# A change to a kernel

A Trainium2 kernel in raw Bass for eight cores. Each change is traced through the code before it is run; then its result is given, and at the end why.

## The inputs

From the reference program:

~~~python
kernel_name = 'mk_xattn_seq_d1_seqx_r4_fb2be4'
~~~

The reference program's inputs, by name, type and shape, before any split over the cores:

~~~text
x: float32 [64, 256, 320]
ctx_2048: float32 [64, 120, 512]
L0_xattn_to_q_w: float32 [320, 320]
L0_xattn_to_k_w: float32 [512, 320]
L0_xattn_to_v_w: float32 [512, 320]
L0_xattn_to_k_object_w: float32 [512, 320]
L0_xattn_to_v_object_w: float32 [512, 320]
L0_xattn_to_k_others_w: float32 [512, 320]
L0_xattn_to_v_others_w: float32 [512, 320]
L0_xattn_to_k_ip_w: float32 [512, 320]
L0_xattn_to_v_ip_w: float32 [512, 320]
L0_xattn_to_out_w: float32 [320, 320]
L0_xattn_to_out_b: float32 [320]
~~~

## The kernel

This version passes the check below. Parts that the changes do not touch are left out, as marked.

~~~python
import concourse.bass as bass
from concourse import mybir
from contextlib import ExitStack
F32 = mybir.dt.float32
F32R = mybir.dt.float32r
BF16 = mybir.dt.bfloat16
ALU = mybir.AluOpType
ACT = mybir.ActivationFunctionType
AX = mybir.AxisListType
NCORES = 8
ALL, S, C = 64, 256, 320
B = ALL // NCORES
CTX, NKEY = 512, 120
HEADS, HD = 20, 16
SEG = [(0, 77), (77, 4), (81, 4), (85, 35)]
NSEG = len(SEG)
SCALE = HD ** -0.5
P = 128
G = 5
NC = 3
SLOTS = 8 * NC
PARTS = 3
QPART = [0, 0, 0, 1, 1, 2]
KPART = [0, 1, 2, 0, 1, 0]
KEY_ROWS = ((0, 1, 2), (3, 4, 5))
NROW = HD * len(QPART)
SHIFT = PARTS * NSEG
PAIRS = HEADS // 2
KC = CTX // P
TXT, IPS = B * SEG[0][1], B * SEG[3][1]
SMALL = B * SEG[1][1]
HALF = B // 2
SMALLS = -1
KTILES = [(c, 0, HALF, 0) for c in range(NC)] + [(c, 0, B, 3) for c in range(NC)] + [(0, 0, B, SMALLS)] + [(c, HALF, HALF, 0) for c in range(NC)]
NKT = len(KTILES)
KT_SMALL = KTILES.index((0, 0, B, SMALLS))
KFIRST = KT_SMALL + 1
KBANK = (0, 1, 2, 3, 0, 1, 2, 3, 2, 3)
def k_bank_before(t):
    return max((u for u in range(t) if KBANK[u] == KBANK[t]), default=-1)
def tiles_of(first, count):
    return [(at, min(first + count - at, P)) for at in range(first, first + count, P)]
VTILES = [(0, *t) for t in tiles_of(0, TXT)] + [(3, *t) for t in tiles_of(0, IPS)] + [(SMALLS, 0, 2 * SMALL)]
NVT = len(VTILES)
VB, NV = 2, 3
TOK_A, TOK_B, WK_TXT, WQ, TOK_IP, WK_IP, WK_OBJ, WK_OTH, WV_IP, WV_TXT, WV_OBJ, WV_OTH, WO = range(13)
SPLITS = (WK_TXT, TOK_A, TOK_IP, WK_IP, WQ, TOK_B, WV_TXT, WV_IP, WO)
LATE_SPLITS = SPLITS[7:]
def split_number(item):
    return SPLITS.index(item) + 1
LOADS = (-374, -11, 218, 348, 429, 605, 868, 977)
INPUTS = (-151, 24, 340, 553, 732, 906, 1073, 1255)
QUERIES = (141, 262, 438, 610, 794, 992, 1168, 1342)
KEYS = (155, 176, 348, 551, 727, 926, 1099, 1268)
MAXIMUMS = (244, 416, 593, 778, 973, 1145, 1318, 1502)
SOFTMAX = (490, 673, 851, 1046, 1204, 1375, 1558, 1738)
SUMS = (703, 867, 1065, 1229, 1399, 1590, 1751, 1946)
WEIGHTS = (905, 1079, 1248, 1435, 1615, 1781, 1958, 2124)
OUTPUTS = (1246, 1510, 1635, 1809, 2002, 2116, 2323, 2681)
RESIDUALS = (594, 1035, 1453, 1605, 1726, 1903, 2047, 2156)
def at(origin, *steps):
    return tuple(tuple(t + step for t in origin) for step in steps)
X_LOAD = at(LOADS, 0)
X_AT = at(INPUTS, 0)
X_LOW = at(INPUTS, 26)
Q_AT = at(QUERIES, 0, 27, 43)
Q_HIGH = at(QUERIES, 17, 37, 69)
Q_LEFT = at(QUERIES, 11, 54, 87)
Q_MID = at(QUERIES, 58, 81, 87)
Q_LOW = at(QUERIES, 89, 96, 103)
Q_LOAD = at(QUERIES, -29, -26, -17)
K_LOAD = at(KEYS, 0, 18)
MAX_AT = at(MAXIMUMS, 0, 26, 54, 75, 93)
MAXIMA = at(MAXIMUMS, 35, 64, 78, 111, 113)
MAX_HIGH = at(MAXIMUMS, 137)
MAX_LEFT = at(MAXIMUMS, 142)
MAX_MID = at(MAXIMUMS, 147)
MAX_LOW = at(MAXIMUMS, 150)
MT_AT = at(MAXIMUMS, 162)
MT_COPY = at(MAXIMUMS, 178)
M_LOAD = at(MAXIMUMS, 111)
SCORES = at(SOFTMAX, 0, 11, 45, 46, 70, 85, 98, 115, 138, 144)
EXPS = at(SOFTMAX, 19, 41, 68, 70, 90, 92, 109, 130, 150, 169)
DENS = at(SUMS, 0)
DEN_COPY = at(SUMS, 31)
INVERT = at(SUMS, 75)
INV_HIGH = at(SUMS, 82)
INV_LEFT = at(SUMS, 73)
INV_MID = at(SUMS, 117)
INV_LOW = at(SUMS, 101)
INV_STACK = at(SUMS, 20, 46, 59)
NORMS = at(WEIGHTS, 0, 6, 33, 53, 67, 76, 109, 116, 129, 135)
NORMALISE = at(WEIGHTS, 35, 58, 71, 83, 103, 111, 134, 138, 176, 179)
V_LOAD = at(WEIGHTS, -223)
V_FILL = at(WEIGHTS, -68)
ATTENDS = at(WEIGHTS, 119, 187, 223)
T_COPY = at(WEIGHTS, 128, 209, 260)
T_LOW = at(WEIGHTS, 154, 213, 244)
BIAS_AT = at(OUTPUTS, -58)
O_AT = at(OUTPUTS, 0, 51)
FINISH = at(OUTPUTS, 35, 85)
OUT_STORE = at(OUTPUTS, 4)
RES_LOAD = at(RESIDUALS, 0)
WO_LOAD = -2857
SPLIT_AT = (315, 350)
K_AT = (-1087, -344, -73)
KEY_HIGH = (-1194, 141, 334)
KEY_REST = (-1190, 145, 338)
KEY_MID = (-833, 238, 490)
KEY_LOW = (-829, 242, 494)
V_AT = (-948, -493, -438, -152, 311, 329, 344, 353, 550)
V_PAD = (-1213, -833, -537, 5, 351, 358, 401, 443, 554)
V_STORE = (-580, -316, -25, 216, 362, 408, 500, 589, 604)
BEGIN, END = -2877, 2806
CHUNKS = ((0, 8), (8, 16), (16, HEADS))
def due(times, now):
    for x, row in enumerate(times):
        for b in range(B):
            if row[b] == now:
                yield b, x
def once(times, now):
    return [x for x, t in enumerate(times) if t == now]
def turns(**times):
    order = sorted((row[b], name, b, x) for name, step in times.items() for b in range(B) for x, row in enumerate(step))
    order = [(name, b, x) for _, name, b, x in order]
    return dict(zip(order[1:], order))
def slot(n):
    g, j = divmod(n, 4)
    return 3 * (4 * (g % 2) + j) + g // 2
def cross_attention(nc, source, out):
    x_t, k_shift = source["x_t"], source["k_shift"]
    v_rows = {s: nc.dram_tensor(f"v_rows{s}", [B, n, C], F32, kind="Internal").ap() for s, n in ((0, SEG[0][1]), (SMALLS, 2 * SEG[1][1]), (3, SEG[3][1]))}
    ctx = ExitStack()
    with ctx:
        def sb(name, shape, dt):
            return ctx.enter_context(nc.sbuf_tensor(name, shape, dt))
        def split_in_place(stack, name, shape):
            with nc.sbuf_tensor(f"{name}_land", shape, F32) as land:
                pass
            return land, stack.enter_context(nc.sbuf_tensor(f"{name}_lo", shape, F32R))
        def ps(name, shape, dt):
            return ctx.enter_context(nc.psum_tensor(name, shape, dt))
        def sem(name):
            return ctx.enter_context(nc.semaphore(name))
        def ring(name, n):
            return [sem(f"{name}{i}") for i in range(n)]
        R, HB, PB = 3, 2, 3
        wq_hi = sb("wq_hi", [P, NC, NC * P], F32R)
        wq_land, wq_lo = split_in_place(ctx, "wq", [P, NC, NC * P])
        wo_hi = sb("wo_hi", [P, NC, C], F32R)
        wo_land, wo_lo = split_in_place(ctx, "wo", [P, NC, C])
        bias_sb = sb("bias_sb", [P, C], F32)
        den_sb = sb("den_sb", [NKEY, G, 32], F32)
        bcast_sb = sb("bcast_sb", [NROW, 8, NKEY], BF16)
        ident = sb("ident_sb", [P, P], BF16)
        halves = sb("halves", [P, 2], F32)
        x_sb = sb("x_sb", [P, 2, NC, S], F32)
        x_hi = sb("x_hi", [P, NC, S], F32R)
        x_lo = sb("x_lo", [P, NC - 1, S], F32R)
        q_part = sb("q_part", [P, PARTS, NC, S], BF16)
        q_rest = sb("q_rest", [P, NC, S], F32)
        q_stack = sb("q_stack", [NROW + SHIFT, R, SLOTS, S], BF16)
        k_blk = sb("k_blk", [P, PARTS, B, NC, NKEY], BF16)
        k_stack = sb("k_stack", [NROW + SHIFT, R, SLOTS, NKEY], BF16)
        m_sb = sb("m_sb", [P, R, 2, NC, NSEG, 8], F32)
        m_rest = sb("m_rest", [P, 2 * NC, NSEG * 8], F32)
        m_part = sb("m_part", [P, 2 * NC, PARTS, NSEG * 8], BF16)
        m_t = sb("m_t", [SHIFT * 8, NC, S], BF16)
        with ExitStack() as early:
            def esb(name, shape, dt):
                return early.enter_context(nc.sbuf_tensor(name, shape, dt))
            wk_hi = esb("wk_hi", [P, KC, NC * P], F32R)
            wk_land, wk_lo = split_in_place(early, "wk", [P, KC, NC * P])
            rest = esb("rest", [P, 2, 512], F32)
            small_k = esb("small_k", [2 * SMALL, NC * P], F32)
            small_order = esb("small_order", [2 * SMALL, 2 * SMALL], F32)
            esb("early_end", [P, 640], F32)
            ip_hi = esb("ip_hi", [P, KC, IPS], F32R)
            ip_land, ip_lo = split_in_place(early, "ip", [P, KC, IPS])
            txt_hi = esb("txt_hi", [P, KC, TXT], F32R)
            txt_land, txt_lo = split_in_place(early, "txt", [P, KC, TXT])
            wip_hi = esb("wip_hi", [P, KC, NC * P], F32R)
            wip_land, wip_lo = split_in_place(early, "wip", [P, KC, NC * P])
            wv_hi = esb("wv_hi", [P, KC, C], F32R)
            wv_land, wv_lo = split_in_place(early, "wv", [P, KC, C])
            obj_land = esb("obj_land", [P, KC, NC * P], F32)
            oth_land = esb("oth_land", [P, KC, NC * P], F32)
            small_tok = esb("small_tok", [P, KC, 2 * SMALL], F32)
            v_raw = esb("v_raw", [P, NV, C], F32)
        p_sb = sb("p_sb", [NKEY, PB, HEADS, S], F32)
        v_land = sb("v_land", [NKEY, C], F32)
        v_sb = sb("v_sb", [NKEY, HB, HEADS, 32], F32)
        xres = sb("xres", [P, HB, 2, C], F32)
        den = sb("den", [P, S], F32)
        inv = sb("inv", [P, S], F32)
        inv_rest = sb("inv_rest", [P, S], F32)
        inv_part = sb("inv_part", [P, PARTS, S], BF16)
        inv_stack = sb("inv_stack", [NROW, HB, 4, S], BF16)
        t_raw = sb("t_raw", [P, S], F32)
        att_hi = sb("att_hi", [P, HB, NC, S], F32R)
        att_lo = sb("att_lo", [P, HB, NC, S], F32R)
        a_ps = ps("a_ps", [P, 2, 512], F32)
        b_ps = ps("b_ps", [P, 2, 2, S], F32)
        r_ps = ps("r_ps", [P, 2, 2, S], F32)
        q_ps = ps("q_ps", [P, 512], F32)
        t_ps = ps("t_ps", [P, 512], F32)
        k_ps = [a_ps[:, 0, :], a_ps[:, 1, :]] + [b_ps[:, i, :, :].rearrange("p a q -> p (a q)") for i in range(2)]
        v_ps = [r_ps[:, i, :, :].rearrange("p a q -> p (a q)") for i in range(2)]
        consts_in = sem("consts_in")
        bias_in = sem("bias_in")
        raw_in = ring("raw_in", WO + 1)
        raw_high, raw_low, proj_low = sem("raw_high"), sem("raw_low"), sem("proj_low")
        small_in = sem("small_in")
        k_proj, k_hi, k_rest, k_mid, k_lo = (sem(n) for n in ("k_proj", "k_hi", "k_rest", "k_mid", "k_lo"))
        small_proj, small_copied = sem("small_proj"), sem("small_copied")
        v_proj, v_cast = sem("v_proj"), sem("v_cast")
        v_out = ring("v_out", NV)
        shift_in = sem("shift_in")
        zeroed = sem("zeroed")
        x_in = ring("x_in", 2)
        k_in, xres_in = ring("k_in", R), ring("xres_in", HB)
        v_in, v_clear, v_filled = sem("v_in"), sem("v_clear"), sem("v_filled")
        x_high = sem("x_high")
        x_low = sem("x_low")
        q_in, m_in = ring("q_in", R), ring("m_in", R)
        stored = ring("stored", HB)
        q_done = sem("q_done")
        q_hi, q_mid = sem("q_hi"), sem("q_mid")
# ... lines 229 to 250 left out
        biased = sem("biased")
        out_done = sem("out_done")
        block = ctx.enter_context(nc.Block())
        def raw_ready(eng, item):
            eng.wait_ge(raw_in[item], 16)
        def v_stores(i, v):
            return sum(32 if VTILES[t][0] == SMALLS else 16 for t in range(i, v, NV))
        def context_done(eng):
            eng.wait_ge(v_proj, NVT)
            for i in range(NV):
                eng.wait_ge(v_out[i], v_stores(i, NVT))
        q_turn = turns(project=Q_AT, turn=MT_AT, out=O_AT)
        t_turn = turns(sums=DENS, attend=ATTENDS)
        def mt_bank():
            return q_ps[0:SHIFT * 8, 0:NC * S // 2].bitcast(BF16).rearrange("p (c q) -> p c q", c=NC)
        def out_bank(b, half):
            return a_ps[:, half, :] if b == B - 1 else q_ps
        def norm_bank(n):
            return r_ps[0:NKEY, n % 2, :, :]
        def score_bank(n):
            return b_ps[0:NKEY, n % 2, :, :]
        def q_bank(b, c):
            return (q_ps, t_ps, r_ps[:, 0, :, :].rearrange("p a q -> p (a q)"))[c] if b == 0 else q_ps
        def run(early, step):
            early()
            for now in range(BEGIN, END):
                step(now)
        def splits(now):
            return [LATE_SPLITS[x] for x in once(SPLIT_AT, now)]
        def k_view(part, t):
            c, b0, nb, s = KTILES[t]
            if s == SMALLS:
                at, n = SEG[1]
                return k_blk[:, part, :, :, at:at + 2 * n].rearrange("p b c n -> p c b n")
            at, n = SEG[s]
            return k_blk[:, part, b0:b0 + nb, c, at:at + n]
        def k_result(t):
            c, b0, nb, s = KTILES[t]
            if s == SMALLS:
                return k_ps[KBANK[t]][:, 0:NC * 2 * SMALL].rearrange("p (c b n) -> p c b n", c=NC, b=B)
            return k_ps[KBANK[t]][:, 0:nb * SEG[s][1]].rearrange("p (b n) -> p b n", b=nb)
        def k_left(t):
            c, b0, nb, s = KTILES[t]
            if s == SMALLS:
                return rest[:, t % 2, 0:NC * 2 * SMALL].rearrange("p (c b n) -> p c b n", c=NC, b=B)
            return rest[:, t % 2, 0:nb * SEG[s][1]].rearrange("p (b n) -> p b n", b=nb)
        HALVES = {TOK_A: slice(0, TXT // 2), TOK_B: slice(TXT // 2, TXT)}
        def raw_view(item):
            if item in HALVES:
                return txt_land[:, :, HALVES[item]]
            tensor, n = {
                WQ: (wq_land, NC * P), TOK_IP: (ip_land, IPS), WK_IP: (wip_land, NC * P), WK_TXT: (wk_land, NC * P),
                WK_OBJ: (obj_land, NC * P), WK_OTH: (oth_land, NC * P), WV_IP: (wip_land, C), WV_TXT: (wv_land, C),
                WV_OBJ: (obj_land, C), WV_OTH: (oth_land, C), WO: (wo_land, C),
            }[item]
            return tensor[:, :, 0:n]
        def high_view(item):
            if item in HALVES:
                return txt_hi[:, :, HALVES[item]]
            return {
                WQ: wq_hi[:, :, :], WO: wo_hi[:, :, :], TOK_IP: ip_hi[:, :, :], WK_IP: wip_hi[:, :, :], WK_TXT: wk_hi[:, :, :],
                WV_IP: wip_hi[:, :, 0:C], WV_TXT: wv_hi[:, :, :],
            }[item]
        def low_view(item):
            if item in HALVES:
                return txt_lo[:, :, HALVES[item]]
            return {
                WQ: wq_lo[:, :, :], WO: wo_lo[:, :, :], TOK_IP: ip_lo[:, :, :], WK_IP: wip_lo[:, :, :], WK_TXT: wk_lo[:, :, :],
                WV_IP: wip_lo[:, :, 0:C], WV_TXT: wv_lo[:, :, :],
            }[item]
        A_BANKS = [((0, 0), (0, 1)), ((0, 2), (0, 3)), ((1, 0), (1, 1)), ((1, 2), (1, 3)), ((0, 4), (1, 4))]
        sources = {
            WQ: source["wq"], TOK_IP: source["ctx_ip"], WK_IP: source["wk3"], TOK_A: source["ctx_txt"][:, 0:TXT // 2],
            TOK_B: source["ctx_txt"][:, TXT // 2:TXT], WK_TXT: source["wk0"], WK_OBJ: source["wk1"], WK_OTH: source["wk2"],
            WV_IP: source["wv3"], WV_TXT: source["wv0"], WV_OBJ: source["wv1"], WV_OTH: source["wv2"], WO: source["wo"],
        }
        @block.sync
        def _(sp):
            def load_x(b):
                if b >= 2:
                    sp.wait_ge(x_low, 2 * (b - 1))
                sp.dma_start(x_sb[:, b % 2, :, :], x_t[b:b + 1, :, :, :].rearrange("o p c q -> (o p) c q")).then_inc(x_in[b % 2], 16)
            def load_raw(item):
                sp.dma_start(raw_view(item), sources[item].rearrange("(k p) n -> p k n", p=P)).then_inc(raw_in[item], 16)
            def early():
                for item in (WK_TXT, TOK_A, TOK_IP, WK_IP):
                    load_raw(item)
                load_x(0)
                load_raw(WQ)
                sp.dma_start(small_tok[:, :, :], source["ctx_small"].rearrange("(k p) n -> p k n", p=P)).then_inc(small_in, 16)
                sp.dma_start(small_order[:, :], source["small_order"]).then_inc(small_in, 16)
                for item in (WK_OBJ, WK_OTH, TOK_B, WV_TXT):
                    load_raw(item)
                for name, dst in (("ident", ident), ("e_den", den_sb), ("e_bcast", bcast_sb), ("wo_rows", halves)):
                    sp.dma_start(dst[:], source[name]).then_inc(consts_in, 16)
                load_x(1)
                for part in range(PARTS):
                    stack_queries(0, part)
                first_keys()
                load_value_weights()
                for i in range(R):
                    sp.dma_start(k_stack[NROW:, i, :, :], k_shift).then_inc(shift_in, 16)
                load_x(2)
            def load_value_weights():
                sp.wait_ge(k_proj, KT_SMALL)
                sp.wait_ge(small_proj, 1)
                for item in (WV_IP, WV_OBJ, WV_OTH):
                    load_raw(item)
            def first_keys():
                for row, part_done in ((0, k_hi), (3, k_hi), (1, k_mid), (2, k_lo)):
                    sp.wait_ge(part_done, KFIRST)
                    sp.dma_start(k_stack[row:NROW:len(KPART), 0, :, :], k_blk[:, KPART[row], 0, :, :]).then_inc(k_in[0], 16)
            def next_x(b, _):
                if b > 2:
                    load_x(b)
            def stack_keys(b, half):
                i = b % R
                if b >= R and half == 0:
                    sp.wait_ge(b_done, PAIRS * (b - R + 1))
                sp.wait_ge(k_lo, KFIRST if b < HALF else NKT)
                for row in KEY_ROWS[half]:
                    sp.dma_start(k_stack[row:NROW:len(KPART), i, :, :], k_blk[:, KPART[row], b, :, :]).then_inc(k_in[i], 16)
            def next_keys(b, half):
                if b > 0:
                    stack_keys(b, half)
            def stack_queries(b, part):
                i = b % R
                if b >= R and part == 0:
                    sp.wait_ge(b_done, PAIRS * (b - R + 1))
                sp.wait_ge((q_hi, q_mid, q_lo)[part], 3 * b + 3)
                for row in [r for r in range(len(QPART)) if QPART[r] == part]:
                    sp.dma_start(q_stack[row:NROW:len(QPART), i, :, :], q_part[:, part, :, :]).then_inc(q_in[i], 16)
            def next_queries(b, part):
                if b > 0:
                    stack_queries(b, part)
            def stack_maxima(b, _):
                i = b % R
                sp.wait_ge(mt_copied, b + 1)
                for c in range(NC):
                    sp.dma_start(q_stack[NROW:, i, c:SLOTS:NC, :], m_t[:, c, :]).then_inc(m_in[i], 16)
            def stack_inverses(b, part):
                i = b % HB
                if b >= HB and part == 0:
                    sp.wait_ge(r_done, PAIRS * (b - HB + 1))
                sp.wait_ge((i_hi, i_mid, i_lo)[part], b + 1)
                sp.dma_start(inv_stack[32 * part:32 * part + 32, i, :, :], inv_part[:, part, :]).then_inc(inv_in[i], 16)
            def load_values(b, _):
                if b == 0:
                    context_done(sp)
                else:
                    sp.wait_ge(v_filled, b)
                for s, rows in v_rows.items():
                    at, n = SEG[1][0] if s == SMALLS else SEG[s][0], rows.shape[1]
                    sp.dma_start(v_land[at:at + n, :], rows[b:b + 1, :, :].rearrange("o n d -> (o n) d")).then_inc(v_in, 16)
            def load_output_weights():
                load_raw(WO)
                sp.dma_start(bias_sb[:, :], source["bias"]).then_inc(bias_in, 16)
            def load_residual(b, _):
                i = b % HB
                if b >= HB:
                    sp.wait_ge(stored[i], 16 * (b // HB))
                sp.dma_start(xres[:, i, :, :], source["x"][b:b + 1, :, :].rearrange("o (p h) c -> (o p) h c", h=2)).then_inc(xres_in[i], 16)
            def store_result(b, _):
                i = b % HB
                sp.wait_ge(out_done, 2 * b + 2)
                sp.dma_start(out[b:b + 1, :, :].rearrange("o (p h) c -> (o p) h c", h=2), xres[:, i, :, :]).then_inc(stored[i], 16)
            def iteration(now):
                steps = [
                    (X_LOAD, next_x),
                    (INV_STACK, stack_inverses),
                    (Q_LOAD, next_queries),
                    (K_LOAD, next_keys),
                    (V_LOAD, load_values),
                    (M_LOAD, stack_maxima),
                    (RES_LOAD, load_residual),
                    (OUT_STORE, store_result),
                ]
                for times, step in steps:
                    for b, x in due(times, now):
                        step(b, x)
                if now == WO_LOAD:
                    load_output_weights()
            run(early, iteration)
            for i in range(HB):
                sp.wait_ge(stored[i], 16 * len(range(i, B, HB)))
        NCONST = 16 * 4
        @block.tensor
        def _(pe):
            def q_bank_free(name, b, x):
                before, b, x = q_turn.get((name, b, x), (None, 0, 0))
                if before == "project":
                    pe.wait_ge(q_hi, 3 * b + x + 1)
                elif before == "turn":
                    pe.wait_ge(mt_copied, b + 1)
                elif before == "out":
                    pe.wait_ge(out_done, 2 * b + x + 1)
            def t_bank_free(name, b, x):
                before, b, x = t_turn.get((name, b, x), (None, 0, 0))
                if before == "sums":
                    pe.wait_ge(d_copied, b + 1)
                elif before == "attend":
                    pe.wait_ge(t_copied, 3 * b + x + 1)
            def project_q(b, c):
                if c == 0:
                    pe.wait_ge(raw_low, split_number(WQ))
                    pe.wait_ge(x_low, 2 * b + 2)
                if b > 0:
                    q_bank_free("project", b, c)
                col = slice(c * P, (c + 1) * P)
                q = q_bank(b, c)[:, 0:S]
                for k in range(NC):
                    nc.tensor.matmul(q, wq_hi[:, k, col], x_hi[:, k, :], start=(k == 0), stop=False)
                    if k < NC - 1:
                        nc.tensor.matmul(q, wq_hi[:, k, col], x_lo[:, k, :], start=False, stop=False)
                for k in range(NC):
                    last = nc.tensor.matmul(q, wq_lo[:, k, col], x_hi[:, k, :], start=False, stop=(k == NC - 1))
                last.then_inc(q_done, 1)
            def next_q(b, c):
                if b > 0:
                    project_q(b, c)
            def scores_for_max(b, a):
                i = b % R
                if a == 0:
                    pe.wait_ge(q_in[i], 16 * len(QPART) * (b // R + 1))
                    pe.wait_ge(k_in[i], 16 * len(KPART) * (b // R + 1))
                    if b == 0:
                        pe.wait_ge(k_rest, KT_SMALL)
                if a > 0 or b > 0:
                    pe.wait_ge(max_done, 5 * b + a)
                for bank, (half, g) in enumerate(A_BANKS[a]):
                    for j in range(4):
                        at = slot(4 * g + j)
                        last = nc.tensor.matmul(a_ps[:, bank, j * NKEY:(j + 1) * NKEY],
                                                q_stack[0:NROW, i, at, half * P:(half + 1) * P],
                                                k_stack[0:NROW, i, at, :], start=True, stop=True)
                last.then_inc(a_done, 1)
            def transpose_max(b, _):
                pe.wait_ge(m_lo, b + 1)
                if b == 0:
                    pe.wait_ge(consts_in, NCONST)
                q_bank_free("turn", b, 0)
                for c in range(NC):
                    for half in range(2):
                        last = nc.tensor.transpose(mt_bank()[:, c, half * P:(half + 1) * P],
                                                   m_part[:, NC * half + c, :, :].rearrange("p a s -> p (a s)"), ident[:, :])
                last.then_inc(mt_done, 1)
            def scores(b, u):
                i, n = b % R, PAIRS * b + u
                if u == 0:
                    pe.wait_ge(shift_in, 16 * R)
                    if b == 0:
                        pe.wait_ge(k_rest, NKT)
                    pe.wait_ge(m_in[i], 48 * (b // R + 1))
                if n >= 2:
                    pe.wait_ge(exp_done, n - 1)
                for h in range(2):
                    at = slot(2 * u + h)
                    last = nc.tensor.matmul(score_bank(n)[:, h, :], k_stack[:, i, at, :], q_stack[:, i, at, :], start=True, stop=True)
                last.then_inc(b_done, 1)
            def reciprocals(b, u):
                i, n = b % HB, PAIRS * b + u
                if u == 0:
                    pe.wait_ge(inv_in[i], 16 * PARTS * (b // HB + 1))
                if n >= 2:
                    pe.wait_ge(p_done, n - 1)
                r = norm_bank(n)
                for h in range(2):
                    g, j = divmod(2 * u + h, 4)
                    last = nc.tensor.matmul(r[:, h, :], bcast_sb[:, 4 * (g // 4) + j, :], inv_stack[:, i, g % 4, :], start=True, stop=True)
                last.then_inc(r_done, 1)
            def denominators(b, _):
                pe.wait_ge(exp_done, PAIRS * (b + 1))
                t_bank_free("sums", b, 0)
                for n in range(HEADS):
                    g, j = divmod(n, 4)
                    last = nc.tensor.matmul(t_ps[32 * j:32 * j + 32, 0:S], den_sb[:, g, :], p_sb[:, b % PB, n, :],
                                            start=(g == 0), stop=(g == G - 1), tile_position=(0, 32 * j), skip_group_check=True)
                last.then_inc(d_done, 1)
            def attend(b, c):
                i = b % HB
                first, end = CHUNKS[c]
                pe.wait_ge(p_done, PAIRS * b + end // 2)
                if c == 0:
                    pe.wait_ge(v_filled, b + 1)
                t_bank_free("attend", b, c)
                for n in range(first, end):
                    g, j = divmod(n, 4)
                    last = nc.tensor.matmul(t_ps[32 * j:32 * j + 32, 0:S], v_sb[:, i, n, :], p_sb[:, b % PB, n, :],
                                            start=(g % 2 == 0), stop=(g % 2 == 1 or g == G - 1), tile_position=(0, 32 * j), skip_group_check=True)
                last.then_inc(v_done, 1)
            def project_out(b, half):
# ... lines 542 to 556 left out
            def iteration(now):
                steps = [
                    (NORMS, reciprocals),
                    (SCORES, scores),
                    (Q_AT, next_q),
                    (ATTENDS, attend),
                    (MT_AT, transpose_max),
                    (O_AT, project_out),
                    (MAX_AT, scores_for_max),
                    (DENS, denominators),
                ]
                for times, step in steps:
                    for b, x in due(times, now):
                        step(b, x)
                for x in once(K_AT, now):
                    k_tile(KFIRST + x)
                for v in once(V_AT, now):
                    v_tile(v)
            def product(out, left, right, done, lows_ready):
                terms = ((0, 0), (0, 1), (1, 0))
                for at, (x, y) in enumerate(terms):
                    if at == 1:
                        pe.wait_ge(raw_low, lows_ready)
                    for k in range(KC):
                        last = nc.tensor.matmul(out, left[x](k), right[y](k),
                                                start=(k == 0 and at == 0), stop=(k == KC - 1 and at == len(terms) - 1))
                last.then_inc(done, 1)
            def small_keys():
                pe.wait_ge(small_in, 32)
                pe.wait_ge(q_hi, 2)
                raw_ready(pe, WK_OBJ)
                raw_ready(pe, WK_OTH)
                for k in range(KC):
                    for item, row in ((WK_OBJ, 0), (WK_OTH, SMALL)):
                        last = nc.tensor.matmul(t_ps[row:row + SMALL, 0:NC * P], small_tok[:, k, row:row + SMALL], raw_view(item)[:, k, :],
                                                start=(k == 0), stop=(k == KC - 1), tile_position=(0, row), skip_group_check=True)
                last.then_inc(small_proj, 1)
# ... lines 594 to 601 left out
                    last.then_inc(k_proj, 1)
                    return
                ready = split_number(TOK_B if b0 > 0 else TOK_A if s == 0 else WK_IP)
                pe.wait_ge(raw_high, ready)
                n = SEG[s][1]
                weight = (wk_hi, wk_lo) if s == 0 else (wip_hi, wip_lo)
                src = (txt_hi, txt_lo) if s == 0 else (ip_hi, ip_lo)
                product(k_ps[KBANK[t]][:, 0:nb * n], [lambda k, x=x: x[:, k, c * P:(c + 1) * P] for x in weight],
                        [lambda k, x=x: x[:, k, b0 * n:(b0 + nb) * n] for x in src], k_proj, ready)
            def v_tile(v):
                s, at, n = VTILES[v]
                if v >= VB:
                    pe.wait_ge(v_cast, v - VB + 1)
                out = v_ps[v % VB]
                if s == SMALLS:
                    for k in range(KC):
                        for item, row in ((WV_OBJ, 0), (WV_OTH, SMALL)):
                            raw_ready(pe, item)
                            last = nc.tensor.matmul(out[row:row + SMALL, 0:C], small_tok[:, k, row:row + SMALL], raw_view(item)[:, k, :],
                                                    start=(k == 0), stop=(k == KC - 1), tile_position=(0, row), skip_group_check=True)
                    last.then_inc(v_proj, 1)
                    return
                if v == 0:
                    pe.wait_ge(q_hi, NC)
                ready = split_number(WV_TXT if s == 0 else WV_IP)
                pe.wait_ge(raw_high, ready)
                weight = (wv_hi, wv_lo) if s == 0 else (wip_hi, wip_lo)
                src = (txt_hi, txt_lo) if s == 0 else (ip_hi, ip_lo)
                product(out[0:n, 0:C], [lambda k, x=x: x[:, k, at:at + n] for x in src],
                        [lambda k, x=x: x[:, k, 0:C] for x in weight], v_proj, ready)
            def early():
                for t in range(NC + 1):
                    k_tile(t)
                for c in range(NC):
                    project_q(0, c)
                for t in range(NC + 1, KT_SMALL):
                    k_tile(t)
                small_keys()
                k_tile(KT_SMALL)
            run(early, iteration)
        @block.scalar
        def _(act):
            def first_keys():
                for row, part_done in ((5, k_hi), (4, k_mid)):
                    act.wait_ge(part_done, KFIRST)
                    act.dma_start(k_stack[row:NROW:len(KPART), 0, :, :], k_blk[:, KPART[row], 0, :, :]).then_inc(k_in[0], 16)
            def high_x(b):
                act.wait_ge(x_in[b % 2], 16 * (b // 2 + 1))
                nc.scalar.activation(x_hi[:, :, :], x_sb[:, b % 2, :, :], ACT.Copy).then_inc(x_high, 1)
            def next_x(b, _):
                if b > 0:
                    act.wait_ge(q_done, 3 * b)
                    high_x(b)
            def high_q(b, c):
                act.wait_ge(q_done, 3 * b + c + 1)
                if b > 0:
                    act.wait_ge(q_in[(b - 1) % R], 16 * len(QPART) * ((b - 1) // R + 1))
                nc.scalar.activation(q_part[:, 0, c, :], q_bank(b, c)[:, 0:S], ACT.Copy)
                nc.scalar.activation(q_rest[:, c, :], q_bank(b, c)[:, 0:S], ACT.Copy).then_inc(q_hi, 1)
            def next_high_q(b, c):
                if b > 0:
                    high_q(b, c)
            def mid_q(b, c):
                act.wait_ge(q_left, 3 * b + c + 1)
                nc.scalar.activation(q_part[:, 1, c, :], q_rest[:, c, :], ACT.Copy).then_inc(q_mid, 1)
            def next_mid_q(b, c):
                if b > 0:
                    mid_q(b, c)
            def exponentials(b, u):
                act.wait_ge(b_done, PAIRS * b + u + 1)
                if b == 0 and u == 0:
                    act.wait_ge(k_lo, NKT)
                if b == 1 and u == 0:
                    context_done(act)
                if b >= PB:
                    act.wait_ge(v_done, 3 * (b - PB) + u // 4 + 1)
                nc.scalar.activation(p_sb[:, b % PB, 2 * u:2 * u + 2, :], score_bank(PAIRS * b + u), ACT.Exp, scale=SCALE).then_inc(exp_done, 1)
            def high_max(b, _):
                act.wait_ge(max_done, 5 * b + 5)
                if b > 0:
                    act.wait_ge(mt_done, b)
                nc.scalar.activation(m_part[:, :, 0, :], m_sb[:, b % R, :, :, :, :].rearrange("p a c s h -> p (a c) (s h)"), ACT.Copy).then_inc(m_hi, 1)
            def mid_max(b, _):
                act.wait_ge(m_left, b + 1)
                nc.scalar.activation(m_part[:, :, 1, :], m_rest[:, :, :], ACT.Copy).then_inc(m_mid, 1)
            def copy_max(b, _):
                act.wait_ge(mt_done, b + 1)
                if b > 0:
                    act.wait_ge(m_in[(b - 1) % R], 48 * ((b - 1) // R + 1))
                nc.scalar.activation(m_t[:, :, :], mt_bank(), ACT.Copy).then_inc(mt_copied, 1)
            def copy_den(b, _):
                if b == 0:
                    context_done(act)
                act.wait_ge(d_done, b + 1)
                if b > 0:
                    act.wait_ge(recip_done, b)
                nc.scalar.activation(den[:, :], t_ps[:, 0:S], ACT.Copy).then_inc(d_copied, 1)
            def high_inv(b, _):
                act.wait_ge(recip_done, b + 1)
                if b > 0:
                    act.wait_ge(inv_in[(b - 1) % HB], 16 * PARTS * ((b - 1) // HB + 1))
                    act.wait_ge(i_left, b)
                nc.scalar.activation(inv_part[:, 0, :], inv[:, :], ACT.Copy).then_inc(i_hi, 1)
            def mid_inv(b, _):
                act.wait_ge(i_left, b + 1)
                nc.scalar.activation(inv_part[:, 1, :], inv_rest[:, :], ACT.Copy).then_inc(i_mid, 1)
            def copy_attention(b, c):
                i = b % HB
                act.wait_ge(v_done, 3 * b + c + 1)
                if c == 0 and b >= HB:
                    act.wait_ge(o_done, 2 * b - 2 * HB + 2)
                if c > 0 or b > 0:
                    act.wait_ge(t_low, 3 * b + c)
                nc.scalar.activation(att_hi[:, i, c, :], t_ps[:, 0:S], ACT.Copy)
                nc.scalar.activation(t_raw[:, :], t_ps[:, 0:S], ACT.Copy).then_inc(t_copied, 1)
            def iteration(now):
                steps = [
                    (EXPS, exponentials),
                    (INV_MID, mid_inv),
                    (X_AT, next_x),
                    (Q_HIGH, next_high_q),
                    (INV_HIGH, high_inv),
                    (MT_COPY, copy_max),
                    (T_COPY, copy_attention),
                    (Q_MID, next_mid_q),
                    (MAX_HIGH, high_max),
                    (DEN_COPY, copy_den),
                    (MAX_MID, mid_max),
                ]
                for times, step in steps:
                    for b, x in due(times, now):
                        step(b, x)
                for item in splits(now):
                    high_raw(item)
                for x in once(KEY_HIGH, now):
                    high_k(KFIRST + x)
                for x in once(KEY_MID, now):
                    mid_k(KFIRST + x)
                for v in once(V_STORE, now):
                    store_v(v)
            def store_v(v):
                s, at, n = VTILES[v]
                act.wait_ge(v_cast, v + 1)
                rows = v_raw[0:n, v % NV, :]
                if s != SMALLS:
                    to = v_rows[s].rearrange("b n d -> (b n) d")
                    act.dma_start(to[at:at + n, :], rows).then_inc(v_out[v % NV], 16)
                    return
                for first in (0, 1):
                    to = v_rows[s][:, first * SEG[1][1]:(first + 1) * SEG[1][1], :]
                    act.dma_start(to, rows[first * SMALL:(first + 1) * SMALL, :]).then_inc(v_out[v % NV], 16)
            def high_raw(item):
                raw_ready(act, item)
                nc.scalar.activation(high_view(item), raw_view(item), ACT.Copy).then_inc(raw_high, 1)
            def high_k(t):
                act.wait_ge(k_proj, t + 1)
                nc.scalar.activation(k_view(0, t), k_result(t), ACT.Copy).then_inc(k_hi, 1)
            def mid_k(t):
                act.wait_ge(k_rest, t + 1)
                nc.scalar.activation(k_view(1, t), k_left(t), ACT.Copy).then_inc(k_mid, 1)
            def early():
                for item in (WK_TXT, TOK_A, TOK_IP):
                    high_raw(item)
                high_k(0)
                mid_k(0)
                high_raw(WK_IP)
                high_x(0)
                high_k(1)
                mid_k(1)
                high_raw(WQ)
                for t in range(2, NC + 1):
                    high_k(t)
                    mid_k(t)
                for c in range(NC):
                    high_q(0, c)
                high_raw(TOK_B)
                for c in range(2):
                    mid_q(0, c)
                    high_k(NC + 1 + c)
                    mid_k(NC + 1 + c)
                mid_q(0, 2)
                act.wait_ge(small_proj, 1)
                nc.scalar.activation(small_k[:, :], t_ps[0:2 * SMALL, 0:NC * P], ACT.Copy).then_inc(small_copied, 1)
                high_raw(WV_TXT)
                high_k(KT_SMALL)
                mid_k(KT_SMALL)
                first_keys()
            run(early, iteration)
        @block.vector
        def _(dve):
            for i in range(R):
                nc.vector.memset(m_sb[:, i, :, :, :, :], 0.0).then_inc(zeroed, 1)
            def maxima(b, a):
                i = b % R
                dve.wait_ge(a_done, 5 * b + a + 1)
                if a == 0 and b >= R:
                    dve.wait_ge(m_left, b - R + 1)
                src = a_ps[:, :, 0:4 * NKEY].rearrange("p a (j n) -> p a j n", j=4)
                (h0, g0), (h1, g1) = A_BANKS[a]
                def dst(s0, s1):
                    m = m_sb[:, i, :, g0 // 2, s0:s1, :].rearrange("p q s (e j) -> p q e j s", e=2)
                    if h0 == h1:
                        return m[:, h0, :, :, :]
                    return m[:, :, 0, :, :]
                for first, count in ((0, 1), (3, 1)):
                    at, n = SEG[first]
                    nc.vector.tensor_reduce(dst(first, first + 1), src[:, :, :, at:at + n], AX.X, ALU.max)
                at, n = SEG[1]
                small = src[:, :, :, at:at + 2 * n].rearrange("p a j (s n) -> p a j s n", s=2)
                nc.vector.tensor_reduce(dst(1, 3), small, AX.X, ALU.max).then_inc(max_done, 1)
            def invert(b, _):
                dve.wait_ge(d_copied, b + 1)
                if b > 0:
                    dve.wait_ge(i_left, b)
                nc.vector.reciprocal(inv[:, :], den[:, :]).then_inc(recip_done, 1)
            def normalise(b, u):
                dve.wait_ge(r_done, PAIRS * b + u + 1)
                both = p_sb[:, b % PB, 2 * u:2 * u + 2, :]
                nc.vector.tensor_tensor(both, norm_bank(PAIRS * b + u), both, ALU.mult).then_inc(p_done, 1)
            def finish(b, half):
                i = b % HB
                dve.wait_ge(o_done, 2 * b + half + 1)
                if half == 0:
                    dve.wait_ge(biased, b + 1)
                nc.vector.tensor_tensor(xres[:, i, half, :], out_bank(b, half)[:, 0:C], xres[:, i, half, :], ALU.add).then_inc(out_done, 1)
            def iteration(now):
                steps = [
                    (FINISH, finish),
                    (INVERT, invert),
                    (NORMALISE, normalise),
                    (MAXIMA, maxima),
                ]
                for times, step in steps:
                    for b, x in due(times, now):
                        step(b, x)
                for v in once(V_PAD, now):
                    pad(v)
                for x in once(KEY_REST, now):
                    rest_of_k(KFIRST + x)
                for item in splits(now - 10):
                    low_raw(item)
                    if item == WO:
                        low_projection()
            def low_raw(item):
                dve.wait_ge(raw_high, split_number(item))
                nc.vector.tensor_tensor(low_view(item), raw_view(item), high_view(item), ALU.subtract).then_inc(raw_low, 1)
            def rest_of_k(t):
                dve.wait_ge(k_hi, t + 1)
                if t >= 2:
                    dve.wait_ge(k_lo, t - 1)
                nc.vector.tensor_tensor(k_left(t), k_result(t), k_view(0, t), ALU.subtract).then_inc(k_rest, 1)
            def pad(v):
                s, at, n = VTILES[v]
                dve.wait_ge(v_proj, v + 1)
                if v >= NV:
                    dve.wait_ge(v_out[v % NV], v_stores(v % NV, v))
                nc.vector.tensor_copy(v_raw[0:n, v % NV, :], v_ps[v % VB][0:n, 0:C]).then_inc(v_cast, 1)
            def low_projection():
                dve.wait_ge(consts_in, NCONST)
                dve.wait_ge(raw_low, split_number(WO))
                nc.vector.tensor_scalar_mul(wo_hi[:, 2, :], wo_hi[:, 2, :], halves[:, 0:1]).then_inc(proj_low, 1)
                nc.vector.tensor_scalar_mul(wo_lo[:, 2, :], wo_lo[:, 2, :], halves[:, 1:2]).then_inc(proj_low, 1)
                dve.wait_ge(proj_low, 2)
                nc.vector.tensor_tensor(wo_lo[:, 2, :], wo_lo[:, 2, :], wo_hi[:, 2, :], ALU.add).then_inc(proj_low, 1)
# ... lines 866 to 882 left out
        def _(pool):
            def left_q(b, c):
                pool.wait_ge(q_hi, 3 * b + c + 1)
                nc.gpsimd.tensor_tensor(q_rest[:, c, :], q_rest[:, c, :], q_part[:, 0, c, :], ALU.subtract).then_inc(q_left, 1)
            def low_q(b, c):
                pool.wait_ge(q_mid, 3 * b + c + 1)
                nc.gpsimd.tensor_tensor(q_part[:, 2, c, :], q_rest[:, c, :], q_part[:, 1, c, :], ALU.subtract).then_inc(q_lo, 1)
            def next_left_q(b, c):
                if b > 0:
                    left_q(b, c)
            def next_low_q(b, c):
                if b > 0:
                    low_q(b, c)
            def left_max(b, _):
                pool.wait_ge(m_hi, b + 1)
                if b > 0:
                    pool.wait_ge(m_lo, b)
                nc.gpsimd.tensor_tensor(m_rest[:, :, :], m_sb[:, b % R, :, :, :, :].rearrange("p a c s h -> p (a c) (s h)"),
                                        m_part[:, :, 0, :], ALU.subtract).then_inc(m_left, 1)
            def low_max(b, _):
                pool.wait_ge(m_mid, b + 1)
                nc.gpsimd.tensor_tensor(m_part[:, :, 2, :], m_rest[:, :, :], m_part[:, :, 1, :], ALU.subtract).then_inc(m_lo, 1)
            def left_inv(b, _):
                pool.wait_ge(i_hi, b + 1)
                if b > 0:
                    pool.wait_ge(i_lo, b)
                nc.gpsimd.tensor_tensor(inv_rest[:, :], inv[:, :], inv_part[:, 0, :], ALU.subtract).then_inc(i_left, 1)
            def low_inv(b, _):
                pool.wait_ge(i_mid, b + 1)
                nc.gpsimd.tensor_tensor(inv_part[:, 2, :], inv_rest[:, :], inv_part[:, 1, :], ALU.subtract).then_inc(i_lo, 1)
            def low_x(b):
                pool.wait_ge(x_high, b + 1)
                nc.gpsimd.tensor_tensor(x_lo[:, :, :], x_sb[:, b % 2, 0:2, :], x_hi[:, 0:2, :], ALU.subtract).then_inc(x_low, 1)
                pool.wait_ge(x_low, 2 * b + 1)
                nc.gpsimd.tensor_tensor(x_hi[P // 2:P, 2, :], x_sb[P // 2:P, b % 2, 2, :], x_hi[P // 2:P, 2, :], ALU.subtract).then_inc(x_low, 1)
                pool.wait_ge(x_low, 2 * b + 2)
            def next_x(b, _):
                if b > 0:
                    low_x(b)
            def add_bias(b, _):
                i = b % HB
                pool.wait_ge(bias_in, 16)
                pool.wait_ge(xres_in[i], 16 * (b // HB + 1))
                nc.gpsimd.tensor_tensor(xres[:, i, :, :], xres[:, i, :, :], bias_sb[:, :].unsqueeze(1).broadcast_to([P, 2, C]), ALU.add).then_inc(biased, 1)
            def fill_values(b, _):
                i = b % HB
# ... lines 929 to 940 left out
            def low_attention(b, c):
                i = b % HB
                pool.wait_ge(t_copied, 3 * b + c + 1)
                nc.gpsimd.tensor_tensor(att_lo[:, i, c, :], t_raw[:, :], att_hi[:, i, c, :], ALU.subtract).then_inc(t_low, 1)
            def iteration(now):
                steps = [
                    (INV_LEFT, left_inv),
                    (Q_LEFT, next_left_q),
                    (T_LOW, low_attention),
                    (MAX_LOW, low_max),
                    (X_LOW, next_x),
                    (INV_LOW, low_inv),
                    (MAX_LEFT, left_max),
                    (Q_LOW, next_low_q),
                    (BIAS_AT, add_bias),
                    (V_FILL, fill_values),
                ]
                for times, step in steps:
                    for b, x in due(times, now):
                        step(b, x)
                for x in once(KEY_LOW, now):
                    low_k(KFIRST + x)
            def low_k(t):
                pool.wait_ge(k_mid, t + 1)
                nc.gpsimd.tensor_tensor(k_view(2, t), k_left(t), k_view(1, t), ALU.subtract).then_inc(k_lo, 1)
            def early():
                low_k(0)
                low_x(0)
                for t in range(1, NC + 1):
                    low_k(t)
                for c in range(NC):
                    left_q(0, c)
                for c in range(2):
                    low_q(0, c)
                    low_k(NC + 1 + c)
                low_q(0, 2)
                low_k(KT_SMALL)
# ... lines 978 to 985 left out
    for s, (at, n) in enumerate(SEG):
# ... lines 987 to 999 left out
def kernel(**inputs):
# ... lines 1001 to 1005 left out
    def head_columns(m):
        full = np.zeros((m.shape[0], NC * 8, HD), m.dtype)
        full[:, :HEADS] = m.reshape(-1, HEADS, HD)
        return np.ascontiguousarray(full.reshape(-1, NC, 8, HD).transpose(0, 1, 3, 2)).reshape(-1, NC * P)
    def query_blocks(x):
        rows = x.reshape(B, P, 2, C).transpose(0, 3, 2, 1).reshape(B, C, S)
        rows = np.concatenate([rows, rows[:, 2 * P:]], axis=1)
        return rows.reshape(B, NC, P, S).transpose(0, 2, 1, 3)
    def tokens(context, first, n, batches):
        part = context[:, first:first + n].reshape(B // batches, batches * n, CTX)
        return part.transpose(0, 2, 1)
# ... lines 1017 to 1039 left out
    aps = {n[3:]: nc.dram_tensor(n, v.shape, mybir.dt.from_np(v.dtype), kind="ExternalInput").ap() for n, v in cores[0].items()}
    out = nc.dram_tensor("out", (B, S, C), F32, kind="ExternalOutput").ap()
# ... lines 1042 to 1045 left out
~~~

## The check

Each version is built for the chip and then run in the instruction-level simulator with its race detector on. The run must end, and the outputs must be finite and agree with the reference within bounds. A version can fail by a data race, a semaphore race, a deadlock, NaN or inf, wrong values, a read of memory that it has not written, or a refusal by the build. The simulator fills memory that was never written with NaN and refuses most reads of bytes that still belong to an earlier tile.

## Change 1, to the kernel above

~~~diff
--- before.py
+++ after.py
@@ -405,15 +405,6 @@
             def load_output_weights():
                 load_raw(WO)
                 sp.dma_start(bias_sb[:, :], source["bias"]).then_inc(bias_in, 16)
-            def load_residual(b, _):
-                i = b % HB
-                if b >= HB:
-                    sp.wait_ge(stored[i], 16 * (b // HB))
-                sp.dma_start(xres[:, i, :, :], source["x"][b:b + 1, :, :].rearrange("o (p h) c -> (o p) h c", h=2)).then_inc(xres_in[i], 16)
-            def store_result(b, _):
-                i = b % HB
-                sp.wait_ge(out_done, 2 * b + 2)
-                sp.dma_start(out[b:b + 1, :, :].rearrange("o (p h) c -> (o p) h c", h=2), xres[:, i, :, :]).then_inc(stored[i], 16)
             def iteration(now):
                 steps = [
                     (X_LOAD, next_x),
@@ -422,8 +413,6 @@
                     (K_LOAD, next_keys),
                     (V_LOAD, load_values),
                     (M_LOAD, stack_maxima),
-                    (RES_LOAD, load_residual),
-                    (OUT_STORE, store_result),
                 ]
                 for times, step in steps:
                     for b, x in due(times, now):
@@ -714,6 +703,15 @@
                     act.wait_ge(t_low, 3 * b + c)
                 nc.scalar.activation(att_hi[:, i, c, :], t_ps[:, 0:S], ACT.Copy)
                 nc.scalar.activation(t_raw[:, :], t_ps[:, 0:S], ACT.Copy).then_inc(t_copied, 1)
+            def load_residual(b, _):
+                i = b % HB
+                if b >= HB:
+                    act.wait_ge(stored[i], 16 * (b // HB))
+                act.dma_start(xres[:, i, :, :], source["x"][b:b + 1, :, :].rearrange("o (p h) c -> (o p) h c", h=2)).then_inc(xres_in[i], 16)
+            def store_result(b, _):
+                i = b % HB
+                act.wait_ge(out_done, 2 * b + 2)
+                act.dma_start(out[b:b + 1, :, :].rearrange("o (p h) c -> (o p) h c", h=2), xres[:, i, :, :]).then_inc(stored[i], 16)
             def iteration(now):
                 steps = [
                     (EXPS, exponentials),
@@ -727,6 +725,8 @@
                     (MAX_HIGH, high_max),
                     (DEN_COPY, copy_den),
                     (MAX_MID, mid_max),
+                    (RES_LOAD, load_residual),
+                    (OUT_STORE, store_result),
                 ]
                 for times, step in steps:
                     for b, x in due(times, now):
~~~

### Trace

1. The diff by hunk.
 - Hunk 1 deletes `load_residual` and `store_result` from the SP block. They touch `xres`, `xres_in`, `stored`, `out_done` and the DRAM tensors `x` and `out`.
 - Hunk 2 drops `(RES_LOAD, ...)` and `(OUT_STORE, ...)` from SP's steps.
 - Hunk 3 defines both in the ACT block, with `act.wait_ge` and `act.dma_start`.
 - Hunk 4 appends the two entries to ACT's steps. Time tables, shapes and counts are unchanged.

2. Operands. ACT may issue plain HWDGE DMAs, and `store_v` already issues some there. Both transfers are F32 to F32 between DRAM and SBUF, with 128 partitions on the SBUF side. They are legal. The final `sp.wait_ge(stored[i], ...)` stays on SP: four stores per slot give 64, so the counts agree.

3. First load, `load_residual(0)`, at 594 with no wait. Does `xres` lie on early buffers that are still in use? The space after the early start holds `p_sb` 61440, `v_land` 1280 and `v_sb` 5120, so `xres` slot 0 covers offsets 67840 to 70400. The early sum up to `wip_lo` is 61696. `wv_hi` then runs to 66816 and `wv_lo` to 71936, so slot 0 overlaps `wv_lo`.
 The last V tile is at PE time 550. ACT reaches 594 after `exponentials(0,4)` at 490+90=580, which waits `b_done` >= 5. `scores(0,4)` is at 490+70=560 on PE, after 550. The skill page on TensorE says matmuls start and complete in program order, so every V product has finished reading. This overlap is closed by `act.wait_ge(b_done, PAIRS * b + u + 1)`.

4. Slot 1 is loaded at 1035. By then ACT has run `exponentials(1,0)` at 673+19=692, with `context_done(act)`. Closed.

5. Later loads. b=2 is at 1453 and waits `stored[0]` >= 16, raised by the store of b=0 placed at OUTPUTS[0]+4=1250, earlier on ACT. b=7 is at 2156 and waits `stored[1]` >= 48; the store of b=5 is at 2120, also earlier. No self-cycle comes from these.

6. First store, `store_result(0)`, on ACT at 1250: `act.wait_ge(out_done, 2 * b + 2)`, that is 2. The increments come from `finish(0,0)` at 1246+35=1281 and `finish(0,1)` at 1246+85=1331 on DVE. ACT's sequencer takes its stream in order, so nothing placed after 1250 on ACT starts until both have run. On SP the same wait held back only DMA issue. Does DVE need later ACT work before 1331?

7. DVE entries between 1250 and 1331 include `invert(3)` at SUMS[3]+75=1229+75=1304. It runs `dve.wait_ge(d_copied, b + 1)`, that is 4. The fourth `d_copied` increment comes from ACT's `copy_den(3)`, placed at 1229+31=1260. 1260 is after 1250 on ACT, and 1304 is before 1331 on DVE.
 The cycle is: ACT store(0) waits for `finish(0,1)`; that stands behind `invert(3)` on DVE; `invert(3)` waits for `copy_den(3)`; `copy_den(3)` stands behind store(0) on ACT. Could another instruction raise `d_copied`? The printed code increments it only in `copy_den`, once per b, so it stands at 3.

8. A second cycle through PE. `project_out(0,1)` is at 1246+51=1297; its body is left out, but `finish` waits `o_done` for it. PE reaches `scores(4,4)` at 1204+70=1274 first, with n=44 and `pe.wait_ge(exp_done, n - 1)`, that is 43. The 43rd increment is `exponentials(4,2)` at 1204+68=1272 on ACT, after 1250. This blocks as well, independently of step 7.

9. A middle and the last store. b=3 at 1813 waits for `finish(3,1)` at 1894, and further ACT work lies between them, but the run never gets there. b=7 at 2685 has no earlier-stage work left, with T_COPY ending at 2384, so it would be harmless. The stall is at b=0.

10. Does anything stop the run before 1250? The only earlier moved accesses are the loads at 594 and 1035, closed in steps 3 and 4. The cycle of step 7 rests on program order and printed waits only, so it holds on every schedule. The forecast is a deadlock at the first result store, with ACT waiting on `out_done` >= 2 and DVE on `d_copied` >= 4.

Verdict before the run: it deadlocks (chance of passing: 2 in 100).

### Result

The version deadlocked.

~~~text
DeadlockException: Deadlock detected!
simulate(): machine quiescent with 43 timeline(s) still parked — deadlock:
  core 0 I-1515: parked on SemWait { wait: SyncWait { sync_type: semaphore, id: 169, ant_name: Some("d_copied"), wait_mode: sem_ge_imm, wait_value: Some(4), wait_reg: None }, receive_overhead_ns: 29 }
  core 0 I-268: parked on SemWait { wait: SyncWait { sync_type: semaphore, id: 155, ant_name: Some("q_mid"), wait_mode: sem_ge_imm, wait_value: Some(21), wait_reg: None }, receive_overhead_ns: 0 }
  core 0 I-2795: parked on SemWait { wait: SyncWait { sync_type: semaphore, id: 184, ant_name: Some("out_done"), wait_mode: sem_ge_imm, wait_value: Some(2), wait_reg: None }, receive_overhead_ns: 4 }
[cut]
~~~

## Trying a fix

Steps 6 and 7 found this fault. The parked waits on `d_copied` at 4 and `out_done` at 2 are its two ends. A repair must place each ACT store after `finish(b, 1)`, and keep the loads of b=6 and b=7 behind the stores of b=4 and b=5.

~~~diff
--- before.py
+++ after.py
@@ -58,5 +58,5 @@
 WEIGHTS = (905, 1079, 1248, 1435, 1615, 1781, 1958, 2124)
 OUTPUTS = (1246, 1510, 1635, 1809, 2002, 2116, 2323, 2681)
-RESIDUALS = (594, 1035, 1453, 1605, 1726, 1903, 2047, 2156)
+RESIDUALS = (594, 1035, 1453, 1605, 1726, 1903, 2100, 2210)
 def at(origin, *steps):
     return tuple(tuple(t + step for t in origin) for step in steps)
@@ -100,5 +100,5 @@
 O_AT = at(OUTPUTS, 0, 51)
 FINISH = at(OUTPUTS, 35, 85)
-OUT_STORE = at(OUTPUTS, 4)
+OUT_STORE = at(OUTPUTS, 86)
 RES_LOAD = at(RESIDUALS, 0)
 WO_LOAD = -2857
~~~

Stores move to 1332 through 2767, below END, so `copy_den(3)` at 1260 and `exponentials(4,2)` at 1272 come first. The stores of b=4 and b=5 at 2088 and 2202 precede the loads at 2100 and 2210, which precede `add_bias` at 2265 and 2623. The tightest older gap is 1721 before 1726. The risk is a chain through PE and SP that needs ACT work past a store; the printed offsets leave it a small margin. Chance of passing: 87 in 100.

The patched version passed the check.

The pass bears out the cure: with both lines changed the cycle is gone and no other fault shows. "A repair must place each ACT store after `finish(b, 1)`" is too wide, since step 9 shows the store of b=7 harmless at 2685. The moved loads of b=6 and b=7 were not tested alone. All of change 1 stays; only the earlier places of the stores and of two loads are given up. The patched version was not run on a chip.

## Why change 1 failed

The rule comes from the code's waits and in-order issue: a wait in ACT's stream holds every later ACT activation, so work behind it cannot feed its producer. In the original kernel the same wait stood on SP, off the engine that runs `copy_den(3)` and `exponentials(4,2)`. The debugging page of the Trainium skill lists unsatisfiable waits as a hang cause, so a chip would hang as well.

The trace in hindsight. The forecast was right, and step 7 decided it. Step 8 has one false claim: "PE reaches `scores(4,4)` at 1204+70=1274 first". `attend(1,1)`, at 1079+187=1266, comes earlier on PE. In `t_turn` it follows `sums` of b=3 at 1229, so it waits for `d_copied` >= 4 and parks there. PE's actual park therefore shares `copy_den(3)` with step 7.

The cycle through `scores(4,4)` does not need `d_copied`, though: with `copy_den(3)` done, PE would still stop at 1274 on `exp_done` 43, so "independently of step 7" holds for that dependency. Step 8 also leaned on the left-out `project_out` body. In the patched version the first store is at 1332, behind both `copy_den(3)` and `exponentials(4,2)`, so both blocks are gone.

The deadlock message does not name the `xres` overlaps in steps 3 and 4. The patched version keeps the loads at 594 and 1035, and its pass agrees with both steps.

To carry over. When a DMA with a semaphore wait moves onto a compute engine's queue, compare its place there with its producer's place, and trace whether any work issued behind it on that engine feeds that producer. If a store is then delayed, check that loads waiting for it on the same queue still come after it.
